# A change to a kernel

A Trainium2 kernel in raw Bass. Each change is traced through the code before it is run; then its result is given, and at the end why.

## The inputs

From the reference program:

~~~python
kernel_name = 'mk_gnn_preln_d1_gnn_r64_d209f4'
_drawn_inputs = setup_inputs
def setup_inputs(seed: int=0):
    np.random.seed(seed)
    _w = jnp.asarray
    def _rec_inputs():
        import jax
        import jax.numpy as jnp
        _gk = jax.random.key(seed)
        x = -0.0001126 + 1 * jax.random.normal(jax.random.fold_in(_gk, 1), (50000, 256), jnp.float32)
        src = jax.random.randint(jax.random.fold_in(_gk, 2), (12500,), 0, 50000, jnp.int32)
        dst = jax.random.randint(jax.random.fold_in(_gk, 3), (12500,), 0, 50000, jnp.int32)
        _o = jnp.argsort(dst, stable=True)
        src = src[_o]
        dst = dst[_o]
        edge_type_8 = jax.random.randint(jax.random.fold_in(_gk, 12), (12500,), 0, 8, jnp.int32)
        return (x, src, dst, edge_type_8)
    x, src, dst, edge_type_8 = _rec_inputs()
    def _L0_gnn_setup():
        import jax, jax.numpy as jnp
        import numpy as np
        N = 30000
        E = 9375
        FIN = 256
        FOUT = 256
        R = 8
        key = jax.random.key(seed)
        ks = jax.random.split(key, 6)
        x = jax.random.normal(ks[0], (N, FIN), dtype=jnp.float32)
        W = jax.random.normal(ks[1], (R, FIN, FOUT), dtype=jnp.float32) * (1.0 / np.sqrt(FIN))
        W_root = jax.random.normal(ks[2], (FIN, FOUT), dtype=jnp.float32) * (1.0 / np.sqrt(FIN))
        bias = jax.random.normal(ks[3], (FOUT,), dtype=jnp.float32) * 0.01
        edge_index = jax.random.randint(ks[4], (2, E), 0, N, dtype=jnp.int64)
        edge_type = jax.random.randint(ks[5], (E,), 0, R, dtype=jnp.int64)
        return {'x': x, 'W': W, 'W_root': W_root, 'bias': bias, 'edge_index': edge_index, 'edge_type': edge_type}
    _L0_gnn_all = _L0_gnn_setup()
    _L0_gnn_in = {k: v for k, v in _L0_gnn_all.items() if k in ('W', 'W_root', 'bias')}
    del _L0_gnn_all
    return {'x': x, 'src': src, 'dst': dst, 'edge_type_8': edge_type_8, 'L0_gnn_W': _L0_gnn_in['W'], 'L0_gnn_W_root': _L0_gnn_in['W_root'], 'L0_gnn_bias': _L0_gnn_in['bias']}
def setup_inputs(seed=0):
    import zlib
    import numpy as np
    out = dict(_drawn_inputs(seed))
    spreads = {}
    factors = {'L0_gnn_bias': 8.0}
    for name, (base, spread) in spreads.items():
        noise = np.random.default_rng([zlib.crc32(name.encode()), seed]).standard_normal(out[name].shape)
        drawn = base * np.exp(spread * noise) if base else spread * noise
        out[name] = jnp.asarray(drawn.astype(out[name].dtype))
    for name, factor in factors.items():
        out[name] = (out[name] * factor).astype(out[name].dtype)
    return out
~~~

## The kernel

This version passes the check below. Parts that the changes do not touch are left out, as marked.

~~~python
from contextlib import ExitStack
import concourse.bass as bass
from concourse import mybir
F32 = mybir.dt.float32
F32R = mybir.dt.float32r
BF16 = mybir.dt.bfloat16
I32 = mybir.dt.int32
ALU = mybir.AluOpType
ACT = mybir.ActivationFunctionType
AX_X = mybir.AxisListType.X
P = 128
DENSE, PAIRS = 4, 2
XRING = 9
MSLOTS, MTILES = 5, 6
ASLOTS, ATILES = 7, 4
PSLOTS = 4
# ... lines 17 to 19 left out
SORT_BLOCKS = 10
AHEAD0, AHEAD = 5, 2
BATCH = 5
RING = 2 * SORT_BLOCKS
PRE, SORT, LINK, MSG, BRIDGE, AGG, ROOT = range(7)
# ... lines 25 to 30 stand in the diff
def cdiv(a, b):
    return -(-a // b)
def wait(eng, sem, value):
# ... lines 34 to 40 stand in the diff
        self.agg = not dense and step.kind == AGG
        self.tile = None if dense else step.nth * step.edge_tiles + 2 * pair
class Step:
    def __init__(self, plan, s):
        self.s = s
        self.kind = max(k for k in range(7) if plan.first[k] <= s)
        self.nth = s - plan.first[self.kind]
        self.xslot, self.x_landed = s % XRING, 16 * (s // XRING + 1)
        self.edge_tiles = {MSG: MTILES, AGG: ATILES}.get(self.kind, 0)
        self.tiles = DENSE + self.edge_tiles
        ring = {MSG: MSLOTS, AGG: ASLOTS}.get(self.kind, 1)
        self.slot, self.turn = self.nth % ring, self.nth // ring
        self.gx = MTILES * self.slot
        self.gm = AGG_M[self.slot % ASLOTS]
class Plan:
    def __init__(self, n, f, e, r):
        self.N, self.F, self.E, self.R = n, f, e, r
        self.GROUP = P * DENSE
        self.STEPS = cdiv(n, self.GROUP)
        self.BLOCK = P - 1
        self.FULL = cdiv(e, self.BLOCK)
        self.BLOCKS = cdiv(self.FULL, ATILES) * ATILES
        self.TILES = cdiv((e + r * (P - 1)) // P, MTILES) * MTILES
        assert self.BLOCKS % SORT_BLOCKS == 0
        lengths = [PRE_STEPS, self.BLOCKS // SORT_BLOCKS, LINK_STEPS, self.TILES // MTILES, BRIDGE_STEPS,
                   self.BLOCKS // ATILES]
        lengths.append(self.STEPS - sum(lengths))
# ... lines 68 to 83 stand in the diff
        return self.steps[s] if 0 <= s < self.STEPS else None
    def job(self, n):
        return self.jobs[n] if 0 <= n < len(self.jobs) else None
def build(nc, x, src, dst, etype, W, W_root, bias, out):
    N, F = x.shape
    R = W.shape[0]
    E = src.shape[0]
    KC = F // P
    pl = Plan(N, F, E, R)
    BLOCK, BLOCKS, TILES, STEPS = pl.BLOCK, pl.BLOCKS, pl.TILES, pl.STEPS
    SORT0, LINK0, MSG0, BRIDGE0, AGG0, ROOT0 = (pl.first[k] for k in (SORT, LINK, MSG, BRIDGE, AGG, ROOT))
    COLS = TILES + BLOCKS
    MSTEPS, ASTEPS = BRIDGE0 - MSG0, ROOT0 - AGG0
# ... lines 97 to 104 stand in the diff
        def sb(name, shape, dt=F32):
            return ctx.enter_context(nc.sbuf_tensor(name, shape, dt))
        early = ExitStack()
        def pre(name, shape, dt=F32):
            return early.enter_context(nc.sbuf_tensor(name, shape, dt))
        def ps(name, shape, dt=F32):
            return ctx.enter_context(nc.psum_tensor(name, shape, dt))
        def sem(name):
            return ctx.enter_context(nc.semaphore(name))
        msgs = nc.dram_tensor("msgs", [TILES * P, F], F32, kind="Internal").ap()
        dsts = nc.dram_tensor("dsts", [BLOCKS, P], F32, kind="Internal").ap()
        wr_sb = sb("wr_sb", [P, KC, F])
        wr_a = sb("wr_a", [P, KC, F], F32R)
        wr_b = sb("wr_b", [P, KC, F], F32R)
        ident = sb("ident", [P, P])
# ... lines 120 to 125 stand in the diff
        wcol = sb("wcol", [P, BLOCKS])
        gidx = sb("gidx", [P, COLS], I32)
        midx = sb("midx", [P, BLOCKS], I32)
        oidx = sb("oidx", [P, BLOCKS], I32)
        packs_i = sb("packs_i", [1, MSTEPS], I32)
        need_i = sb("need_i", [1, 2, BLOCKS], I32)
        xr = [sb(f"xr{u}", [P, DENSE, F]) for u in range(XRING)]
        gs = sb("gs", [P, GTILES, F])
        smat = [sb(f"smat{u}", [P, ATILES, P]) for u in range(2)]
        raw = [sb(f"raw{u}", [P, DENSE + MTILES, 3]) for u in range(2)]
        std = [sb(f"std{u}", [P, DENSE + MTILES]) for u in range(2)]
        rstd = [sb(f"rstd{u}", [P, DENSE + MTILES]) for u in range(4)]
        nmean = [sb(f"nmean{u}", [P, DENSE + MTILES]) for u in range(4)]
        h = [sb(f"h{v}", [P, 2, F]) for v in range(2)]
        whole = ExitStack()
        hT = [whole.enter_context(nc.sbuf_tensor(f"hT{v}", [P, 2 * KC, P], F32)) for v in range(2)]
# ... lines 142 to 151 stand in the diff
        iota_f = pre("iota_f", [P, P])
        line_i = pre("line_i", [P, 1], I32)
        line_f = pre("line_f", [P, 1])
        types_i = pre("types_i", [P, R], I32)
        types = pre("types", [P, R])
        bias3 = pre("bias3", [P, F])
        bres = pre("bres", [P, F])
        rowd_i = pre("rowd_i", [BLOCKS, P + 1], I32)
# ... lines 160 to 179 left out
        coll = pre("coll", [P, BLOCKS])
# ... lines 181 to 183 left out
        tile_type = pre("tile_type", [1, TILES])
        packs = pre("packs", [1, 2, TILES // 2])
        need = pre("need", [1, 2, BLOCKS])
        link_col = pre("link_col", [BLOCKS, 4, R])
# ... lines 188 to 195 stand in the diff
        psT = [ps(f"psT{v}", [P, 2 * KC, P]) for v in range(2)]
        psO = [ps(f"psO{v}", [P, 2, F]) for v in range(PSLOTS)]
        psR = ps("psR", [P, 512])
        psP = ps("psP", [P, 512])
        s_fill = sem("s_fill")
        s_pool = sem("s_pool")
        s_eps = sem("s_eps")
# ... lines 203 to 208 stand in the diff
        s_warm = sem("s_warm")
        rows_made = sem("rows_made")
        s_c = sem("s_c")
        s_pp = sem("s_pp")
        s_pv = sem("s_pv")
        s_cols = sem("s_cols")
        s_lane = sem("s_lane")
        s_tile = sem("s_tile")
        s_perm = sem("s_perm")
        s_gidx = sem("s_gidx")
        s_turned = sem("s_turned")
# ... lines 220 to 227 stand in the diff
        g_in = [sem(f"g_in{u}") for u in range(MSLOTS)]
        a_in = [sem(f"a_in{t}") for t in range(ASTEPS)]
        m_in = [sem(f"m_in{u}") for u in range(ASLOTS)]
        m_out = [sem(f"m_out{u}") for u in range(MSLOTS)]
# ... lines 232 to 240 left out
        hb_ready = sem("hb_ready")
        wa_ready = sem("wa_ready")
        wb_ready = sem("wb_ready")
        prods = sem("prods")
        joins = sem("joins")
        fin_d = sem("fin_d")
        fin_e = sem("fin_e")
# ... lines 248 to 256 left out
            r0 = min(st.s * pl.GROUP, LASTROW)
            return t[r0:r0 + pl.GROUP, :].rearrange("(p j) f -> p (j f)", p=P)
        def flat(t):
# ... lines 260 to 265 stand in the diff
            if st.kind == MSG:
                return gs[:, st.gx + 2 * q:st.gx + 2 * q + 2, :]
            b = st.nth * ATILES + 2 * q
            return orow[:, b:b + 2, :]
        @block.sync
        def _(sp):
            LAST = pl.FULL - 1
            TAIL = E - (BLOCK * LAST - 1)
            def load_list(row, lst, width, signal):
                body = bass.AP(tensor=lst.tensor, offset=BLOCK - 1, ap=[[BLOCK, LAST - 1], [1, width]])
                sp.dma_start(row[1:LAST, 0:width], body).then_inc(signal, 16)
                sp.dma_start(row[0:1, 1:width], lst[0:width - 1].rearrange("(a c) -> a c", a=1)).then_inc(signal, 16)
                sp.dma_start(row[LAST:LAST + 1, 0:TAIL],
                             lst[E - TAIL:E].rearrange("(a c) -> a c", a=1)).then_inc(signal, 16)
            def load_x(s):
                sp.dma_start(flat(xr[s % XRING]), node_rows(x, pl.step(s))).then_inc(x_in[s % XRING], 16)
            sp.wait_ge(s_fill, 1)
            b1 = bias.rearrange("(a c) -> a c", a=1)
            for j in range(3):
                sp.dma_start(bias3[32 * j:32 * j + 1, :], b1).then_inc(s_bias, 16)
            sp.wait_ge(s_fill, 4)
            load_list(rowt_i, etype, P, s_ltype)
            load_x(1)
# ... lines 289 to 300 stand in the diff
            def relay(st):
                sp.wait_ge(x_out[st.xslot], st.x_landed)
                sp.sem_inc(rows_out, 1)
                if st.s + XRING < STEPS:
                    load_x(st.s + XRING)
            for st in pl.steps:
                sp.wait_ge(fin_d, PAIRS * (st.s + 1))
                if st.s == STEPS - 1:
                    relay(pl.step(st.s - 1))
                sp.dma_start(node_rows(out, st), flat(xr[st.xslot])).then_inc(x_out[st.xslot], 16)
                if st.kind == MSG:
                    sp.wait_ge(fin_e, last_edge(st))
                    sp.dma_start(msgs[st.nth * MTILES * P:(st.nth + 1) * MTILES * P, :].rearrange("(k p) f -> p k f", k=MTILES),
                                 gs[:, st.gx:st.gx + MTILES, :]).then_inc(m_out[st.slot], 16)
                if st.s == MSG0 + 1:
                    sp.wait_ge(s_dst, 1)
                    sp.dma_start(dsts[:, :], rowe[:, :]).then_inc(s_dsts, 16)
                if st.s == BRIDGE0:
                    sp.wait_ge(s_dsts, 16)
                    for t in range(2):
                        spread_dst(pl.step(AGG0 + t))
                if st.kind == AGG and st.s + 2 < ROOT0:
                    sp.wait_ge(fin_e, last_edge(st))
                    spread_dst(pl.step(st.s + 2))
                if 0 < st.s < STEPS - 1:
                    relay(pl.step(st.s - 1))
            relay(pl.step(STEPS - 1))
        @block.gpsimd
        def _(pool):
            G = nc.gpsimd
            G.memset(bias3[:, :], 0.0).then_inc(s_fill, 1)
            G.memset(rowt_i[:, :], R).then_inc(s_fill, 1)
            G.memset(rows_i[:, :], 0).then_inc(s_fill, 1)
            G.memset(rowd_i[:, :], PAD).then_inc(s_fill, 1)
            G.memset(eps[:, :], EPS).then_inc(s_eps, 1)
            G.memset(ident[:, :], 0.0).then_inc(s_pool, 1)
            G.memset(ones_all[:, :], 1.0).then_inc(s_pool, 1)
            G.memset(ones_agg[:, :], 1.0).then_inc(s_pool, 1)
            G.iota(iota_i[:, :], [[1, P]], base=0, channel_multiplier=0).then_inc(s_pool, 1)
            G.iota(types_i[:, :], [[1, R]], base=0, channel_multiplier=0).then_inc(s_pool, 1)
            G.memset(upper[:, :], 0.0).then_inc(s_pool, 1)
            G.memset(ones[:, :], 1.0).then_inc(s_pool, 1)
            G.memset(notfirst[:, :], 1.0).then_inc(s_pool, 1)
            G.iota(line_i[:, :], [[0, 1]], base=0, channel_multiplier=1).then_inc(s_line, 1)
            pool.wait_ge(s_pool, 8)
            G.affine_select(out=ident[:, :], in_=ident[:, :], compare_op=ALU.not_equal, fill=1.0,
                            base=0, pattern=[[-1, P]], channel_multiplier=1).then_inc(s_pool, 1)
            G.memset(ones_agg[:, 0:1], 0.0).then_inc(s_pool, 1)
# ... lines 349 to 363 stand in the diff
                    G.indirect_dma_start(
                        out=gs[:, st.gx + k, :], out_offset=None, in_=x[:, :],
                        in_offset=bass.IndirectOffsetOnAxis(ap=gidx[:, c:c + 1], axis=0)).then_inc(g_in[st.slot], 16)
            def gather_block(b):
                G.indirect_dma_start(
                    out=orow[:, b, :], out_offset=None, in_=x[:, :],
                    in_offset=bass.IndirectOffsetOnAxis(ap=gidx[:, TILES + b:TILES + b + 1], axis=0)
                ).then_inc(a_in[b // ATILES], 16)
            def gather_m(st):
                for k in range(ATILES):
                    c = st.nth * ATILES + k
                    G.indirect_dma_start(
                        out=gs[:, st.gm + k, :], out_offset=None, in_=msgs[:, :],
                        in_offset=bass.IndirectOffsetOnAxis(ap=midx[:, c:c + 1], axis=0)).then_inc(m_in[st.slot], 16)
            pool.wait_ge(s_gidx, 1)
            for s in range(MSG0, BRIDGE0):
                st = pl.step(s)
                wait(pool, m_out[st.slot], 16 * st.turn)
# ... lines 382 to 388 stand in the diff
                        gather_block(b)
            fetched = min(AHEAD * (MSTEPS - AHEAD0), free_after_sort)
            pool.wait_ge(fin_e, last_edge(pl.step(BRIDGE0 - 1)))
# ... lines 392 to 397 left out
            for u in range(MSLOTS):
                pool.wait_ge(m_out[u], 16 * sum(1 for i in range(MSTEPS) if i % MSLOTS == u))
            pool.sem_inc(fetches, 1)
            for t in range(ASLOTS):
                gather_m(pl.step(AGG0 + t))
            for s in range(AGG0, ROOT0):
                if s >= AGG0 + 1 and s - 1 + ASLOTS < ROOT0:
                    pool.wait_ge(fin_e, last_edge(pl.step(s - 1)))
                    pool.sem_inc(fetches, 1)
                    gather_m(pl.step(s - 1 + ASLOTS))
# ... lines 408 to 410 left out
            for b in range(pl.FULL):
                if b % ATILES == 0:
                    pool.wait_ge(fin_e, last_edge(pl.step(AGG0 + b // ATILES)))
                steps_needed = G.value_load(need_i[0:1, 1, b:b + 1], min_val=1, max_val=STEPS)
                pool.wait_ge(rows_out, steps_needed)
                pool.sem_inc(fetches, 1)
                G.indirect_dma_start(
                    out=out[:, :], out_offset=bass.IndirectOffsetOnAxis(ap=oidx[:, b:b + 1], axis=0),
# ... lines 419 to 421 left out
        def _(act):
            A = nc.scalar
            A.dma_start(flat(xr[0]), node_rows(x, pl.step(0))).then_inc(x_in[0], 16)
            A.dma_start(wr_sb[:, :, :], W_root.rearrange("(k p) f -> p k f", p=P)).then_inc(s_wr, 16)
            act.wait_ge(s_eps, 1)
            A.activation(warm[:, :], eps[:, :], ACT.Sqrt).then_inc(s_warm, 1)
            def deviations(st):
                n, u = st.tiles, st.s % 2
                act.wait_ge(stats, st.s + 1)
                A.activation(std[u][:, 0:n], raw[u][:, 0:n, 2], ACT.Sqrt, scale=1.0 / F,
                             bias=eps[:, 0:1]).then_inc(std_ready, 1)
            def norm(j):
                st, u = j.step, j.step.s % 4
                if j is st.jobs[0]:
                    act.wait_ge(ln_ready, st.s + 1)
                wait(act, turned, j.n - 1)
                for c in range(2):
                    t = 2 * j.pair + c
                    rows1 = xr[st.xslot][:, t, :] if j.dense else edge_x(st, j.pair)[:, c, :]
                    t += 0 if j.dense else DENSE
                    ins = A.activation(h[j.n % 2][:, c, :], rows1, ACT.Relu,
                                       scale=rstd[u][:, t:t + 1], bias=nmean[u][:, t:t + 1])
                ins.then_inc(normed, 1)
            def evacuate(j):
                act.wait_ge(turned, j.n + 1)
                wait(act, prods, j.n - 1)
                into = hT_a if j.split else hT
                A.activation(into[j.n % 2][:, :, :], psT[j.n % 2][:, :, :], ACT.Copy).then_inc(hT_ready, 1)
            def carry_on(j, c):
                b = j.tile + c + 1
                if b == BLOCKS:
                    return
                to = pl.step(AGG0 + b // ATILES)
                if b % ATILES == 0:
# ... lines 456 to 470 stand in the diff
            deviations(pl.step(1))
            act.wait_ge(s_wr, 16)
            A.activation(wr_a[:, :, :], wr_sb[:, :, :], ACT.Copy).then_inc(wa_ready, 1)
            for st in pl.steps:
                after_edges = st.s > 0 and pl.step(st.s - 1).kind in EDGES
                nxt, far = pl.step(st.s + 1), pl.step(st.s + 2)
                if after_edges and st.kind not in EDGES:
                    deviations(nxt)
                for i, j in enumerate(st.jobs):
                    for back_by in (2, 1):
                        old = pl.job(j.n - 1 - back_by)
# ... lines 482 to 492 stand in the diff
                    deviations(far)
        @block.vector
        def _(dve):
            V = nc.vector
            chain, pe_done = [0], [0]
            def link(ins):
                chain[0] += 1
                ins.then_inc(s_c, 1)
# ... lines 501 to 504 left out
            def to_pe(ins):
                ins.then_inc(s_pv, 1)
            def bn(st, pairs):
                for q in pairs:
                    if q == 0:
                        dve.wait_ge(x_in[st.xslot], st.x_landed)
                    if q == PAIRS:
                        if st.kind == MSG:
                            dve.wait_ge(g_in[st.slot], 16 * MTILES * (st.turn + 1))
                        else:
                            dve.wait_ge(a_in[st.nth], 16 * ATILES)
                    rows2 = xr[st.xslot][:, 2 * q:2 * q + 2, :] if q < PAIRS else edge_x(st, q - PAIRS)
                    ins = V.bn_stats(raw[st.s % 2][:, 2 * q:2 * q + 2, :].rearrange("p t c -> p (t c)"),
                                     rows2.rearrange("p t f -> p f t"))
                    if q == st.tiles // 2 - 1:
                        ins.then_inc(stats, 1)
            def scales(st):
# ... lines 522 to 525 left out
                ins = V.scalar_tensor_tensor(out=nmean[u][:, 0:n], in0=raw[st.s % 2][:, 0:n, 1], scalar=-1.0,
                                             in1=rstd[u][:, 0:n], op0=ALU.mult, op1=ALU.mult)
                if st.kind == AGG:
                    ins.then_inc(nm_ready, 1)
                    dve.wait_ge(nm_ready, st.nth + 1)
                    V.memset(rstd[u][0:1, DENSE:n], 0.0)
                    ins = V.memset(nmean[u][0:1, DENSE:n], 0.0)
                ins.then_inc(ln_ready, 1)
            def all_pairs(st):
                return range(st.tiles // 2)
            def bias_parts():
                dve.wait_ge(s_bias, 48)
                link(V.tensor_copy(bias_rows[:, :], bias3[:, :]))
                link(V.tensor_tensor(bres[:, :], bias3[:, :], bias_rows[:, :], ALU.subtract))
                V.tensor_copy(bias_rows[32:64, :], bres[32:64, :])
                link(V.tensor_copy(bias_rows[64:P, :], bres[64:P, :]))
                link(V.tensor_tensor(bres[64:P, :], bres[64:P, :], bias_rows[64:P, :], ALU.subtract))
                V.tensor_copy(bias_rows[64:P, :], bres[64:P, :]).then_inc(rows_made, 1)
            def take_types():
# ... lines 545 to 547 left out
                tb = rowt[:, :].rearrange("b (a j) -> b a j", a=1).broadcast_to([BLOCKS, R, P])
                yb = types[0:BLOCKS, :].rearrange("b (r a) -> b r a", a=1).broadcast_to([BLOCKS, R, P])
                link(V.tensor_tensor(by_type(onehot), tb, yb, ALU.is_equal))
# ... lines 551 to 553 left out
            def type_starts():
# ... lines 555 to 560 left out
                link(V.tensor_tensor(total[:, 4, :], total[:, 3, :], total[:, 2, :], ALU.subtract))
# ... lines 562 to 564 left out
            def places():
                ob = total[0:BLOCKS, 5, :].rearrange("b (r a) -> b r a", a=1).broadcast_to([BLOCKS, R, P])
# ... lines 567 to 581 left out
            def take_columns():
                from_pe()
                V.tensor_copy(coll[:, :], psP[:, 0:BLOCKS]).then_inc(s_cols, 1)
                link(V.tensor_copy(colq[:, :], psP[:, BLOCKS:2 * BLOCKS]))
                link(V.tensor_copy(cols_[:, :], psP[:, 2 * BLOCKS:3 * BLOCKS]))
            first_tasks = (take_types, rank_types, type_starts, places, own_places, take_sources, split_places, take_columns)
# ... lines 588 to 593 stand in the diff
            def take_sorted():
                dve.wait_ge(s_perm, BLOCKS)
                V.tensor_copy(gidx[:, 0:TILES], psR[:, 0:TILES]).then_inc(s_gidx, 1)
            def types_of_tiles():
# ... lines 598 to 601 left out
            def pack_types():
                from_pe()
                link(V.tensor_copy(tile_type[:, :], psP[0:1, 0:TILES]))
# ... lines 605 to 608 left out
                part = packs[:, 1, 0:MSTEPS]
                link(V.scalar_tensor_tensor(out=part, in0=three[:, 2, :], scalar=float(R * R), in1=three[:, 1, :],
                                            op0=ALU.mult, op1=ALU.add))
                link(V.scalar_tensor_tensor(out=part, in0=part, scalar=float(R * R), in1=three[:, 0, :],
                                            op0=ALU.mult, op1=ALU.add))
                V.tensor_copy(packs_i[:, :], part).then_inc(s_types, 1)
            def take_destinations():
                dve.wait_ge(s_ldst, 48)
                link(V.tensor_copy(rowd[:, :], rowd_i[:, :]))
# ... lines 618 to 620 left out
            def destination_rows():
                link(V.tensor_tensor(rowx[:, :], rowd[:, 0:P], rowd[:, 1:P + 1], ALU.is_equal))
# ... lines 623 to 626 left out
            def destination_columns():
                from_pe()
                V.tensor_copy(gidx[:, TILES:COLS], psP[:, 0:BLOCKS]).then_inc(s_turned, 1)
# ... lines 630 to 632 left out
            def same_rows():
                sb8 = rowx[:, 0:P - 1].rearrange("b (a j) -> b a j", a=1).broadcast_to([BLOCKS, R, P - 1])
# ... lines 635 to 642 left out
            def run_ends():
                link(V.tensor_copy(link_col[:, 0, :], by_type(rank)[:, :, P - 1]))
                link(V.tensor_copy(link_col[:, 1, :], by_type(back)[:, :, 1]))
                link(V.tensor_copy(link_col[:, 2, :], rowx[:, 0:1].broadcast_to([BLOCKS, R])))
# ... lines 647 to 692 left out
            msg_tasks = {0: take_destinations, 1: destination_rows, 2: destination_columns, 3: same_rows,
                         4: forward_runs, 5: backward_runs, 6: run_ends, 7: join_blocks, 8: forward_joined,
                         9: backward_joined, 10: own_counts, 11: weights, 12: take_weights, 13: steps_needed}
            def select(st):
                dve.wait_ge(d_in[st.nth % 2], 16 * (st.nth // 2 + 1))
                for k in range(ATILES):
                    b = st.nth * ATILES + k
                    ins = V.tensor_scalar(smat[st.nth % 2][:, k, :], smat[st.nth % 2][:, k, :], cold[:, b:b + 1],
                                          wcol[:, b:b + 1], ALU.is_equal, ALU.mult)
                ins.then_inc(s_ready, 1)
            def split(j):
                if j and j.split:
                    dve.wait_ge(hT_ready, j.n + 1)
                    wait(dve, prods, j.n - 1)
                    V.tensor_tensor(hT_b[j.n % 2][:, :, :], psT[j.n % 2][:, :, :], hT_a[j.n % 2][:, :, :].bitcast(F32),
                                    ALU.subtract).then_inc(hb_ready, 1)
            def finish(j):
                st, v = j.step, j.n % PSLOTS
                if j.dense:
                    dve.wait_ge(prods, j.n + 1)
# ... lines 713 to 718 stand in the diff
                    else:
                        dve.wait_ge(joins, BLOCKS)
# ... lines 721 to 726 stand in the diff
            bn(pl.step(0), range(PAIRS))
            bias_parts()
            scales(pl.step(0))
            dve.wait_ge(s_pool, 12)
            bn(pl.step(1), range(PAIRS))
            scales(pl.step(1))
            for st in pl.steps:
                nxt, far = pl.step(st.s + 1), pl.step(st.s + 2)
                after_edges = st.s > 0 and pl.step(st.s - 1).kind in EDGES
                if st.s == AGG0:
# ... lines 737 to 756 stand in the diff
                    scales(nxt)
                if st.kind == PRE:
                    first_tasks[2 * st.nth]()
                if st.s == LINK0:
                    take_sorted()
                sort = (2 * (st.s + 1 - SORT0), 2 * (st.s + 1 - SORT0) + 1) if nxt and nxt.kind == SORT else ()
                if st.kind == SORT:
                    for c in sort[:1]:
                        one_hot_tiles(c)
                if far:
                    bn(far, all_pairs(far))
                split(pl.job(st.jobs[0].n + 1))
                finish(st.jobs[0])
                if st.kind == PRE:
                    first_tasks[2 * st.nth + 1]()
                    for c in sort[:1]:
                        one_hot_tiles(c)
                if st.s == 0:
                    dve.wait_ge(wa_ready, 1)
                    V.tensor_tensor(wr_b[:, :, :], wr_sb[:, :, :], wr_a[:, :, :].bitcast(F32),
# ... lines 777 to 782 stand in the diff
                    pack_types()
                if far:
                    scales(far)
                split(pl.job(st.jobs[1].n + 1))
                finish(st.jobs[1])
                if nxt and nxt.kind == AGG:
                    select(nxt)
        @block.tensor
        def _(pe):
            MM = nc.tensor.matmul
# ... lines 793 to 796 left out
            def count_types():
                from_dve()
                rowtot = total[0:BLOCKS, 0, :]
                MM(psP[0:BLOCKS, 0:R], upper[0:BLOCKS, 0:BLOCKS], rowtot, start=True, stop=True)
                MM(psP[:, 16:16 + R], ones[0:BLOCKS, :], rowtot, start=True, stop=True).then_inc(s_pp, 1)
            def turn_rows(*rows_):
                from_dve()
                for i, row in enumerate(rows_):
                    ins = nc.tensor.transpose(psP[:, i * BLOCKS:(i + 1) * BLOCKS], row, ident[0:BLOCKS, 0:BLOCKS])
                ins.then_inc(s_pp, 1)
            def turn_types():
                from_dve()
                nc.tensor.transpose(psP[0:1, 0:TILES], tile_col[0:TILES, :], ident[0:TILES, 0:TILES]).then_inc(s_pp, 1)
            def turn_ends():
                from_dve()
                for c in range(4):
                    ins = nc.tensor.transpose(psP[0:R, c * BLOCKS:(c + 1) * BLOCKS], link_col[:, c, :],
                                              ident[0:BLOCKS, 0:BLOCKS])
                ins.then_inc(s_pp, 1)
            def turn_carries():
                from_dve()
                for c in range(2):
                    ins = nc.tensor.transpose(psR[0:BLOCKS, c * R:(c + 1) * R], carry_row[:, 4 + c, :], ident[0:R, 0:R])
                ins.then_inc(s_pp, 1)
            def turn_weights():
                from_dve()
                nc.tensor.transpose(psP[:, 0:BLOCKS], roww[:, :], ident[0:BLOCKS, 0:BLOCKS])
                nc.tensor.transpose(psP[0:1, BLOCKS:2 * BLOCKS], rowd[:, P - 1:P],
                                    ident[0:BLOCKS, 0:BLOCKS]).then_inc(s_pp, 1)
# ... lines 826 to 832 stand in the diff
                pe.wait_ge(normed, j.n + 1)
                wait(pe, hT_ready, j.n - 1)
                old = pl.job(j.n - 2)
                if old and old.split:
                    pe.wait_ge(hb_ready, old.k + 1)
                for t in range(2):
                    for k in range(KC):
                        ins = nc.tensor.transpose(psT[j.n % 2][:, t * KC + k, :], h[j.n % 2][:, t, k * P:(k + 1) * P],
                                                  ident[:, :])
                ins.then_inc(turned, 1)
# ... lines 843 to 849 stand in the diff
                v, u = j.n % PSLOTS, j.n % 2
                pe.wait_ge(hT_ready, j.n + 1)
# ... lines 852 to 872 stand in the diff
                        pe.wait_ge(wb_ready, 1)
                    if i == 2:
                        pe.wait_ge(hb_ready, j.k + 1)
                    for t in range(2):
                        for k in range(KC):
                            ins = MM(psO[v][:, t, :], left[u][:, t * KC + k, :], right[:, k, :], start=False,
                                     stop=(not j.agg and i == len(terms) - 1 and t == 1 and k == KC - 1),
                                     skip_group_check=True)
                ins.then_inc(prods, 1)
                if j.agg:
                    join(j, 0)
            def join(j, c):
                st, b = j.step, j.tile + c
                if b % ATILES == 0:
                    pe.wait_ge(s_ready, st.nth + 1)
                    pe.wait_ge(m_in[st.slot], 16 * ATILES * (st.turn + 1))
                pe.wait_ge(carry, b + 1)
                MM(psO[j.n % PSLOTS][:, c, :], smat[st.nth % 2][:, b % ATILES, :], gs[:, st.gm + b % ATILES, :],
                   start=False, stop=True, skip_group_check=True).then_inc(joins, 1)
            pe.wait_ge(s_pool, 12)
            turn(pl.job(0))
            pe.wait_ge(s_wr, 16)
            pe.wait_ge(rows_made, 1)
            types_now = []
            for st in pl.steps:
                sort = range(st.nth * SORT_BLOCKS, (st.nth + 1) * SORT_BLOCKS) if st.kind == SORT else ()
                if st.kind == MSG:
                    types_now = types_of(st)
                for b in sort[:SORT_BLOCKS // 2]:
                    permute(b)
                for i, j in enumerate(st.jobs):
                    if pl.job(j.n + 1):
                        turn(pl.job(j.n + 1))
                    product(j, types_now)
                    before = pl.job(j.n - 1)
                    if before and before.agg:
# ... lines 909 to 915 left out
                    if i == 2 and st.kind == MSG:
                        if st.nth == 2:
                            turn_rows(rowg[:, :], rowp[:, :], rowo[:, :], rowd[:, 0:P])
                        if st.nth == 7:
                            turn_ends()
                        if st.nth == 8:
                            turn_carries()
                        if st.nth == 12:
# ... lines 924 to 943 left out
~~~

## The check

Each version is built for the chip and then run in the instruction-level simulator with its race detector on. The run must end, and the outputs must be finite and agree with the reference within bounds. A version can fail by a data race, a semaphore race, a deadlock, NaN or inf, wrong values, a read of memory that it has not written, or a refusal by the build. The simulator fills memory that was never written with NaN and refuses most reads of bytes that still belong to an earlier tile.

## Change 1, to the kernel above

~~~diff
--- before.py
+++ after.py
@@ -25,6 +25,8 @@
 EDGES = (MSG, AGG)
 ORDER = {MSG: "EDEDE", AGG: "EDED"}
 SPLIT = {PRE: (), SORT: (1,), LINK: (0, 1), MSG: (0, 1), BRIDGE: (0, 1), AGG: (0, 1), ROOT: (0, 1)}
+SEEDED_EDGES = (0,)
+SEEDED = {PRE: (), SORT: (0, 1), LINK: (0, 1), MSG: (0, 1), BRIDGE: (0, 1), AGG: (0, 1), ROOT: (1,)}
 PRE_STEPS, LINK_STEPS, BRIDGE_STEPS = 4, 6, 4
 GTILES = MSLOTS * MTILES
 AGG_M = (0, 4, 8, 12, 16, 20, 24)
@@ -34,7 +36,8 @@
     if value > 0:
         eng.wait_ge(sem, value)
 class Job:
-    def __init__(self, n, step, pair, dense, number, k, split):
+    def __init__(self, n, step, pair, dense, number, k, split, b, seeded):
+        self.b, self.seeded = b, seeded
         self.n, self.step, self.pair, self.dense, self.split, self.k = n, step, pair, dense, split, k
         self.d = number if dense else None
         self.e = None if dense else number
@@ -68,16 +71,18 @@
         assert min(lengths) > 0
         self.first = [sum(lengths[:k]) for k in range(len(lengths) + 1)]
         self.steps = [Step(self, s) for s in range(self.STEPS)]
-        self.jobs, dense, edges, split = [], 0, 0, 0
+        self.jobs, dense, edges, split, seeds = [], 0, 0, 0, 0
         for st in self.steps:
             st.jobs, count = [], [0, 0]
             for c in ORDER.get(st.kind, "DD"):
                 is_dense = c == "D"
                 pair = count[is_dense]
                 count[is_dense] += 1
-                halves = pair in SPLIT[st.kind] if is_dense else True
-                j = Job(len(self.jobs), st, pair, is_dense, dense if is_dense else edges, split, halves)
+                halves = pair in SPLIT[st.kind] if is_dense else st.kind == AGG
+                j = Job(len(self.jobs), st, pair, is_dense, dense if is_dense else edges, split, halves,
+                        seeds, pair in SEEDED[st.kind] if is_dense else st.kind == AGG and pair in SEEDED_EDGES)
                 dense, edges, split = dense + is_dense, edges + (not is_dense), split + halves
+                seeds += j.seeded
                 st.jobs.append(j)
                 self.jobs.append(j)
     def step(self, s):
@@ -97,8 +102,6 @@
     LASTROW = N - pl.GROUP
     PAD = N + 10000
     FLAT = R * P
-    WPARTS = 4
-    WPART = KC * R * F // WPARTS
     assert F == 2 * P and PAD + 1 < (1 << 16) and TILES <= P and BLOCKS <= P and R == 1 << TYPE_BITS
     ctx = ExitStack()
     with ctx:
@@ -120,6 +123,8 @@
         eps = sb("eps", [P, 1])
         warm = sb("warm", [P, 1])
         bias_rows = sb("bias_rows", [P, F], BF16)
+        bias_two = sb("bias_two", [P, 2, F])
+        bias_agg = sb("bias_agg", [P, 2, F])
         ones_all = sb("ones_all", [P, P], BF16)
         ones_agg = sb("ones_agg", [P, P], BF16)
         cold = sb("cold", [P, BLOCKS])
@@ -142,10 +147,9 @@
         whole.close()
         hT_a = [sb(f"hT_a{v}", [P, 2 * KC, P], F32R) for v in range(2)]
         hT_b = [sb(f"hT_b{v}", [P, 2 * KC, P], F32R) for v in range(2)]
-        w_sb = pre("w_sb", [P, KC * R * F])
         lanes = pre("lanes", [P, RING, P])
         tiles1 = pre("tiles1", [P, RING, TILES])
-        under_sort = KC * R * F + RING * (P + TILES)
+        under_sort = RING * (P + TILES)
         upper = pre("upper", [P, P])
         ones = pre("ones", [P, P])
         iota_i = pre("iota_i", [P, P], I32)
@@ -188,8 +192,7 @@
         link_row = pre("link_row", [R, 4, BLOCKS])
         carry_row = pre("carry_row", [R, 6, BLOCKS])
         roww = pre("roww", [BLOCKS, P])
-        w_a = pre("w_a", [P, KC * R * F], F32R)
-        w_b = pre("w_b", [P, KC * R * F], F32R)
+        w_sb = pre("w_sb", [P, KC * R * F])
         early.close()
         orow = sb("orow", [P, BLOCKS, F])
         free_after_sort = under_sort // F
@@ -203,6 +206,9 @@
         s_wr = sem("s_wr")
         s_w = sem("s_w")
         s_bias = sem("s_bias")
+        s_btwo = sem("s_btwo")
+        s_lane0 = sem("s_lane0")
+        seeds = sem("seeds")
         s_ltype = sem("s_ltype")
         s_lsrc = sem("s_lsrc")
         s_ldst = sem("s_ldst")
@@ -220,8 +226,6 @@
         s_types = sem("s_types")
         s_need = sem("s_need")
         s_weights = sem("s_weights")
-        s_rounded = sem("s_rounded")
-        s_halved = sem("s_halved")
         s_line = sem("s_line")
         x_in = [sem(f"x_in{u}") for u in range(XRING)]
         x_out = [sem(f"x_out{u}") for u in range(XRING)]
@@ -260,6 +264,8 @@
             return t[:, :, :].rearrange("p a b -> p (a b)")
         def by_type(t):
             return t[:, 0:FLAT].rearrange("b (r j) -> b r j", r=R)
+        def lanes_on_dve(c):
+            return c % 8 == 7
         def last_edge(st):
             return max(j.e for j in st.jobs if not j.dense) + 1
         def edge_x(st, q):
@@ -289,12 +295,15 @@
             load_list(rows_i, src, P, s_lsrc)
             for s in range(2, 5):
                 load_x(s)
+            for t in range(2):
+                sp.dma_start(bias_two[:, t, :], b1.broadcast_to([P, F])).then_inc(s_btwo, 16)
+                sp.dma_start(bias_agg[:, t, :], b1.broadcast_to([P, F])).then_inc(s_btwo, 16)
+            load_list(rowd_i, dst, P + 1, s_ldst)
+            for s in range(5, XRING):
+                load_x(s)
             for k in range(KC):
                 sp.dma_start(w_sb[:, k * R * F:(k + 1) * R * F].rearrange("p (r o) -> p r o", r=R),
                              W[:, k * P:(k + 1) * P, :].rearrange("r p o -> p r o")).then_inc(s_w, 16)
-            for s in range(5, XRING):
-                load_x(s)
-            load_list(rowd_i, dst, P + 1, s_ldst)
             def spread_dst(st):
                 rows4 = dsts[st.nth * ATILES:(st.nth + 1) * ATILES, :].rearrange("k e -> (k e)").rearrange("(a c) -> a c", a=1)
                 sp.dma_start(flat(smat[st.nth % 2]), rows4.broadcast_to([P, ATILES * P])).then_inc(d_in[st.nth % 2], 16)
@@ -349,15 +358,12 @@
             G.affine_select(out=upper[:, :], in_=upper[:, :], compare_op=ALU.is_ge, fill=1.0,
                             base=0, pattern=[[-1, P]], channel_multiplier=1).then_inc(s_pool, 1)
             G.memset(by_type(notfirst)[:, :, 0:1], 0.0).then_inc(s_pool, 1)
-            for c in range(WPARTS):
-                pool.wait_ge(s_rounded, c + 1)
-                part = slice(c * WPART, (c + 1) * WPART)
-                G.tensor_tensor(w_b[:, part], w_sb[:, part], w_a[:, part].bitcast(F32), ALU.subtract).then_inc(s_halved, 1)
             pool.wait_ge(s_cols, 1)
             for b in range(BLOCKS):
-                wait(pool, s_perm, b + 1 - RING)
-                G.tensor_scalar(lanes[:, b % RING, :], iota_f[:, :], coll[:, b:b + 1], None,
-                                ALU.is_equal).then_inc(s_lane, 1)
+                if not lanes_on_dve(b // BATCH):
+                    wait(pool, s_perm, b + 1 - RING)
+                    G.tensor_scalar(lanes[:, b % RING, :], iota_f[:, :], coll[:, b:b + 1], None,
+                                    ALU.is_equal).then_inc(s_lane, 1)
             def gather_x(st):
                 for k in range(MTILES):
                     c = st.nth * MTILES + k
@@ -382,7 +388,6 @@
                 gather_x(st)
                 if st.nth == AHEAD0 - 1:
                     pool.wait_ge(s_turned, 3)
-                    pool.wait_ge(s_halved, WPARTS)
                     pool.sem_inc(fetches, 1)
                 if st.nth >= AHEAD0:
                     for b in range(AHEAD * (st.nth - AHEAD0), min(AHEAD * (st.nth + 1 - AHEAD0), free_after_sort)):
@@ -456,15 +461,14 @@
                     act.wait_ge(m_in[to.slot], 16 * ATILES * (to.turn + 1))
                 act.wait_ge(joins, b)
                 A.activation(gs[0:1, to.gm + b % ATILES, :], psO[j.n % PSLOTS][0:1, c, :], ACT.Copy).then_inc(carry, 1)
-            def take_message(j):
-                if j and not j.dense and not j.agg:
-                    act.wait_ge(prods, j.n + 1)
-                    A.activation(edge_x(j.step, j.pair), psO[j.n % PSLOTS][:, :, :], ACT.Copy).then_inc(fin_e, 1)
-            def round_weights(c):
-                if c == 0:
-                    act.wait_ge(s_w, 16 * KC)
-                A.activation(w_a[:, c * WPART:(c + 1) * WPART], w_sb[:, c * WPART:(c + 1) * WPART],
-                             ACT.Copy).then_inc(s_rounded, 1)
+            def seed(j):
+                if not j or not j.seeded:
+                    return
+                if j.b == 0:
+                    act.wait_ge(s_lane0, 1)
+                old = pl.job(j.n - PSLOTS)
+                act.wait_ge(fin_d if old.dense else fin_e, (old.d if old.dense else old.e) + 1)
+                A.activation(psO[j.n % PSLOTS][:, :, :], (bias_agg if j.agg else bias_two)[:, :, :], ACT.Copy).then_inc(seeds, 1)
             deviations(pl.step(0))
             for j in pl.step(0).jobs:
                 norm(j)
@@ -482,11 +486,9 @@
                         if old and old.agg:
                             carry_on(old, back_by - 1)
                     evacuate(j)
-                    take_message(pl.job(j.n - 2))
+                    seed(pl.job(j.n + 1))
                     if pl.job(j.n + 2):
                         norm(pl.job(j.n + 2))
-                    if 2 <= st.s < 4:
-                        round_weights(2 * (st.s - 2) + i)
                     if i == 0 and after_edges and st.kind in EDGES:
                         deviations(nxt)
                 if far and st.kind not in EDGES:
@@ -588,6 +590,8 @@
             def one_hot_tiles(c):
                 for b in range(c * BATCH, (c + 1) * BATCH):
                     wait(dve, s_perm, b + 1 - RING)
+                    if lanes_on_dve(c):
+                        V.tensor_scalar(lanes[:, b % RING, :], iota_f[:, :], coll[:, b:b + 1], None, ALU.is_equal)
                     ins = V.tensor_scalar(tiles1[:, b % RING, :], iota_f[:, 0:TILES], colq[:, b:b + 1], cols_[:, b:b + 1],
                                           ALU.is_equal, ALU.mult)
                 ins.then_inc(s_tile, 1)
@@ -713,6 +717,9 @@
                     rows2 = xr[st.xslot][:, 2 * j.pair:2 * j.pair + 2, :]
                     V.scalar_tensor_tensor(out=rows2, in0=psO[v][:, :, :], scalar=0.0, in1=rows2,
                                            op0=ALU.max, op1=ALU.add).then_inc(fin_d, 1)
+                elif st.kind == MSG:
+                    dve.wait_ge(prods, j.n + 1)
+                    V.tensor_copy(edge_x(st, j.pair), psO[v][:, :, :]).then_inc(fin_e, 1)
                 else:
                     if j.tile + 2 < BLOCKS:
                         dve.wait_ge(carry, j.tile + 3)
@@ -721,6 +728,9 @@
                     rows2 = edge_x(st, j.pair)
                     V.scalar_tensor_tensor(out=rows2, in0=psO[v][:, :, :], scalar=0.0, in1=rows2,
                                            op0=ALU.max, op1=ALU.add).then_inc(fin_e, 1)
+            def clear_lane():
+                dve.wait_ge(s_btwo, 64)
+                V.memset(bias_agg[0:1, :, :], 0.0).then_inc(s_lane0, 1)
             dve.wait_ge(s_pool, 5)
             link(V.tensor_copy(iota_f[:, :], iota_i[:, :]))
             link(V.tensor_copy(types[:, :], types_i[:, :]))
@@ -737,20 +747,21 @@
                     dve.wait_ge(m_in[st.slot], 16 * ATILES)
                     V.memset(gs[0:1, st.gm, :], 0.0).then_inc(carry, 1)
                 if st.kind in EDGES:
-                    pieces = list(all_pairs(far))
+                    pieces = iter(all_pairs(far))
                     for i, j in enumerate(st.jobs):
+                        last = i == len(st.jobs) - 1
                         split(pl.job(j.n + 1))
                         if i == 1 and after_edges:
                             scales(nxt)
-                        if j.dense:
+                        if j.dense or st.kind == MSG:
                             finish(j)
-                        if i < len(pieces):
-                            bn(far, pieces[i:i + 1] if i < len(st.jobs) - 1 else pieces[i:])
+                        if not last:
+                            bn(far, [q for _, q in zip(range(2 if i == len(st.jobs) - 2 else 1), pieces)])
                         if j.dense and st.kind == AGG:
                             finish(pl.job(j.n - 1))
-                        if i == 2 and nxt.kind == AGG:
+                        if i == 0 and nxt.kind == AGG:
                             select(nxt)
-                        if i == 3 and st.kind == MSG and st.nth in msg_tasks:
+                        if last and st.kind == MSG and st.nth in msg_tasks:
                             msg_tasks[st.nth]()
                     continue
                 if after_edges:
@@ -777,6 +788,8 @@
                                     ALU.subtract).then_inc(wb_ready, 1)
                 for c in sort[1:]:
                     one_hot_tiles(c)
+                if st.s == 2:
+                    clear_lane()
                 if st.s == LINK0 + 1:
                     types_of_tiles()
                 if st.s == LINK0 + 2:
@@ -826,7 +839,8 @@
             def permute(b):
                 if b % BATCH == 0:
                     pe.wait_ge(s_tile, b // BATCH + 1)
-                pe.wait_ge(s_lane, b + 1)
+                if not lanes_on_dve(b // BATCH):
+                    pe.wait_ge(s_lane, 1 + sum(1 for o in range(b) if not lanes_on_dve(o // BATCH)))
                 MM(psR[:, 0:TILES], lanes[:, b % RING, :], tiles1[:, b % RING, :],
                    start=(b == 0), stop=(b == BLOCKS - 1)).then_inc(s_perm, 1)
             def turn(j):
@@ -843,7 +857,7 @@
             def types_of(st):
                 if st.s == MSG0:
                     pe.wait_ge(s_types, 1)
-                    pe.wait_ge(s_halved, WPARTS)
+                    pe.wait_ge(s_w, 16 * KC)
                 pack = nc.tensor.value_load(packs_i[0:1, st.nth:st.nth + 1], min_val=0, max_val=(1 << TYPE_BITS * MTILES) - 1)
                 return [(pack >> (TYPE_BITS * e)) & (R - 1) for e in range(MTILES)]
             def product(j, types_now):
@@ -852,21 +866,20 @@
                 old = pl.job(j.n - PSLOTS)
                 if old:
                     pe.wait_ge(fin_d if old.dense else fin_e, (old.d if old.dense else old.e) + 1)
+                if j.seeded:
+                    pe.wait_ge(seeds, j.b + 1)
                 if not j.dense and not j.agg:
-                    for i, (left, right) in enumerate(((hT_a, w_a), (hT_a, w_b), (hT_b, w_a))):
-                        if i == 2:
-                            pe.wait_ge(hb_ready, j.k + 1)
-                        for t in range(2):
-                            r = types_now[2 * j.pair + t]
-                            for k in range(KC):
-                                ins = MM(psO[v][:, t, :], left[u][:, t * KC + k, :], right[:, bass.ds(r * F + k * R * F, F)],
-                                         start=(i == 0 and t == 0 and k == 0), stop=(i == 2 and t == 1 and k == KC - 1),
-                                         skip_group_check=True)
+                    for t in range(2):
+                        r = types_now[2 * j.pair + t]
+                        for k in range(KC):
+                            ins = MM(psO[v][:, t, :], hT[u][:, t * KC + k, :], w_sb[:, bass.ds(r * F + k * R * F, F)],
+                                     start=(t == 0 and k == 0), stop=(t == 1 and k == KC - 1), skip_group_check=True)
                     ins.then_inc(prods, 1)
                     return
-                MM(psO[v][:, :, :], (ones_agg if j.agg else ones_all)[:, :],
-                   bias_rows[:, :].rearrange("p (a f) -> p a f", a=1).broadcast_to([P, 2, F]),
-                   start=True, stop=False, skip_group_check=True)
+                if not j.seeded:
+                    MM(psO[v][:, :, :], (ones_agg if j.agg else ones_all)[:, :],
+                       bias_rows[:, :].rearrange("p (a f) -> p a f", a=1).broadcast_to([P, 2, F]),
+                       start=True, stop=False, skip_group_check=True)
                 terms = ((hT_a, wr_a), (hT_a, wr_b), (hT_b, wr_a)) if j.split else ((hT, wr_sb),)
                 for i, (left, right) in enumerate(terms):
                     if i == 1 and j.k == 0:
~~~

### Trace

1. Hunks in order.
 - Constants: SEEDED and SEEDED_EDGES added.
 - Job: gains `b` and `seeded`. Plan: MSG edges lose `split`.
 - WPARTS and WPART dropped; bias_two and bias_agg added (2 KiB each).
 - w_sb moved to the end of `early`; w_a and w_b dropped; `under_sort` shrinks.
 - Semaphores: s_btwo, s_lane0, seeds added; s_rounded, s_halved dropped.
 - SP: bias broadcasts added, loads reordered.
 - Pool: w_b work dropped; lanes chunks with c % 8 == 7 skipped.
 - ACT: take_message and round_weights dropped, `seed` added.
 - DVE: writes the skipped lanes, finishes MSG edges, clears bias_agg lane 0, respaces bn, select and msg_tasks.
 - PE: new s_lane count, s_w wait, MSG product in plain fp32, bias matmul skipped when seeded.

2. Numbers. E=12500 gives FULL=99, BLOCKS=100, TILES=108, MSTEPS=18, ASTEPS=25. PRE is steps 0 to 3, jobs 0 to 7. Job n uses bank psO[n%4], [P,2,256] fp32, exactly 2 KiB.

3. Does a seeded bank keep its seed? ScalarE writes do not touch the written bits, and a matmul without the first flag adds only where the bit is set (the Trainium skill, PSUM page, which warns that a nonzero seed is safe only there). SEEDED[PRE] is empty, so jobs 0 to 3 each open their bank with the bias matmul, `start=True` over all 512 columns and 128 partitions, which sets every bit. A seeded job has `start=False` throughout and clears nothing. An MSG job clears the bank at t=0,k=0 and sets columns 0-255; t=1,k=0 then overwrites and sets 256-511. Every bit is set again by the end of each job, so job 8, job 9 and every later seeded job add onto the seed.

4. Is the seed value right? bias_two holds the fp32 bias in every partition, where the bias matmul sums three bf16 parts. ones_agg has column 0 zero, so output partition 0 got no bias; `V.memset(bias_agg[0:1, :, :], 0.0)` gives the same. Four DMAs of 16 meet `dve.wait_ge(s_btwo, 64)` only when all have landed, and ACT waits s_lane0 before seed 0, which covers bias_two as well. A ScalarE fp32 copy from SBUF to PSUM is a legal write.

5. Can `seed` meet another access to its bank? It waits for finish of job n-4. For a dense job that finish follows prods. For an AGG edge, finish waits `carry >= tile+3`, which is ACT's own row read for c=1, itself after joins reached tile+2; the last pair waits joins 100. So PE writes, ACT row reads and DVE reads of n-4 are over. PE's product then waits `seeds >= j.b+1`; b counts seeded jobs in order and ACT seeds in job order. No unordered pair here.

6. Can ACT hang in `seed`? At job n ACT waits finish(n-3).
 - First: job 7 seeds 8 and needs finish(4) and clear_lane, both in DVE step 2. Those need ACT only up to evacuate(5) and deviations(4), issued in ACT step 2.
 - MSG: D0 is seeded at E0 and needs finish of n0-3, in the previous step.
 - AGG, jobs n0..n0+3: at n0+3 the next E0 is seeded and needs finish(n0). DVE does that at i=1 and needs the carry for c=1; ACT issues that carry at the top of n0+3, before `seed`. PE's join for it needs the carry of n0+2 and product(n0+1), whose seed was issued at n0. Finish(E1) needs the carry at n0+5; ACT's seeds at n0+4 and earlier need only finish(n0+1) or older.
 - ROOT: the first seeded job has D0 of the last AGG step as its predecessor.
 No cycle appears.

7. MSG edges: `hT[u]` shares bytes with hT_a[u], since whole.close() precedes hT_a of equal size. evacuate waits `prods >= n-1`, so job n-2, the last reader, is done whichever name it used. `split` numbering k skips these jobs, and hb_ready waits use old.k, so counts agree. w_sb is fp32 like hT, moving width 256. Nothing stale.

8. Who fills w_sb before PE reads it? Two SP DMAs, and PE waits `s_w, 16 * KC` at MSG0. Who overwrites it? orow gathers. under_sort = 20*(128+108) = 4720 words, so free_after_sort = 18; 18 blocks use 18432 of 18880 bytes, inside lanes and tiles1. Those are dead once s_gidx follows s_perm 100. nth=13 gathers 16 and 17, nth=14 an empty range. Blocks from 18 on follow `pool.wait_ge(fin_e, last_edge(pl.step(BRIDGE0 - 1)))`, which comes after every MSG product. The removed s_halved wait guarded bytes that no longer lie there. Lines 392-397 and 408-410, which issue the rest, are left out.

9. Space: the permanent tensors with orow (102400 bytes) come to about 202100 bytes per partition, against about 208 KiB usable, and `early` shrank by 32 KiB. Fits.

10. Lanes. c=7 covers blocks 35-39, slots 15-19; DVE waits s_perm 16 to 20, so permutes 15-19 have read them. Pool's next use, b=55, waits s_perm 36. PE waits s_tile 8, incremented by the chunk's last tiles1 write on the same in-order engine. At b=40 PE waits s_lane 1+35=36, and Pool's 36th increment is block 40. Chunk 15 is alike. Does DVE read coll without a wait after its own write? The VectorE page warns that its drain does not make a same-engine read safe. The coll copy is followed by linked copies and many instructions, with take_columns in step 3 and chunk 7 in step SORT0+2; DVE waits on PE's s_perm in between, and PE's lanes for those permutes came from Pool after s_cols. Ordered.

11. MSG finish: DVE waits prods n+1, then writes edge_x. ACT's norm read of those rows precedes turn and product, so it is done. fin_e has DVE as its only incrementer, in edge order; SP's store and Pool's refill hang on it and on m_out as before.

12. bn spacing: zip draws from range first, so no piece is lost. MSG with five pairs: 1,1,1,2. AGG with four: 1,1,2. Two-pair targets end at i=1. The stats increment sits on the last pair. All precede ACT's deviations in the next step.

13. select at i=0 of AGG step s waits for the spread that SP issues after fin_e of step s-1. DVE finished that step's E1 before reaching step s, and SP's other waits there are on DMAs. A stall at most. The smat slot is the one joined in s-1, free by the same fin_e. msg_tasks at i=4 still precede the next step's PE turns at i=2, and PE's turn for task 2 waits on task 1, one step back. Lines 909-943 are partly left out; what is printed agrees.

14. Weighing: no fault was met. The riskiest new access is the ScalarE seed under matmuls with `start=False`; it is closed by SEEDED[PRE] being empty, so each bank's bits are set by a full-width start first, and by `pe.wait_ge(seeds, j.b + 1)`. The forecast is a pass, with residual doubt in the omitted lines and the hand-traced carry chain.

Verdict before the run: it passes the check (chance of passing: 84 in 100).

### Result

The version passed the check.

## Why change 1 passed

A near version deadlocked:

~~~text
DeadlockException: Deadlock detected!
simulate(): machine quiescent with 6 timeline(s) still parked — deadlock:
  Core 0: ACT waits for DVE, DVE waits for ACT.
  Core 0: ACT is stuck at I-4248 (Activation, kernel.py:436): stats (Sem188) is 38 and must be >= 39. DVE I-7059 (BNStats, kernel.py:519) would add 1, but comes 17 instructions after I-7029, where DVE is stuck; 32 more instructions would add to it.
  Core 0: DVE is stuck at I-7029 (EventSemaphore, just before kernel.py:711): hT_ready (Sem195) is 126 and must be >= 127. ACT I-4251 (Activation, kernel.py:454) would add 1, but comes 2 instructions after I-4248, where ACT is stuck; 173 more instructions would add to it.
[cut]
~~~

From that version to this one:

~~~diff
--- before.py
+++ after.py
@@ -757,5 +757,5 @@
                             finish(j)
                         if not last:
-                            bn(far, [q for q, _ in zip(pieces, range(2 if i == len(st.jobs) - 2 else 1))])
+                            bn(far, [q for _, q in zip(range(2 if i == len(st.jobs) - 2 else 1), pieces)])
                         if j.dense and st.kind == AGG:
                             finish(pl.job(j.n - 1))
~~~

The place most easily broken is the redistribution of `bn` over the jobs of an edge step. `pieces` is now one shared iterator, and `zip(range(...), pieces)` asks the range first, so an exhausted range ends the zip without touching `pieces`. This is Python's rule for zip, applied to the printed code.

The near version wrote `zip(pieces, range(...))`. Each call then took one extra piece, while any was left, and dropped it. With five pairs, 1 and 3 vanish but 4 still runs, so `stats` is incremented. With two pairs, 0 runs and 1 is lost, and with it `ins.then_inc(stats, 1)`.

The first two-pair target of an edge step is BRIDGE0 = 4+10+6+18 = 38. Its increment is the 39th, exactly what the message lacks: "38 and must be >= 39". ACT waits in `deviations(nxt)` of step 37 at job 125, before `evacuate(126)`. DVE waits hT_ready 127 in `split(pl.job(j.n + 1))`, before the later BNStats I-7059. The message's 32 further adders fit too: of the 60 steps 38 to 97, targets 38, 39 and 44 to 68 lose theirs, leaving 33, I-7059 included.

The kernel before the change sliced a list, which loses nothing. The seeded PSUM sums also hold, because SEEDED[PRE] is empty and the full-width `start=True` matmul sets the bits first.

The trace in hindsight. The forecast was right. Step 12 decided it: "zip draws from range first, so no piece is lost", with the splits 1,1,1,2 and 1,1,2, which recount correctly. Step 3 closes the other large risk, the nonzero seed, from the skill page's rule on written bits. One small slip, in step 6: "needs finish of n0-3, in the previous step" fails on the first MSG step, where n0 = 40 and job 37 belongs to step 18, two back; the conclusion stands. A second slip, in step 13: "SP's other waits there are on DMAs" overlooks `sp.wait_ge(fin_d, PAIRS * (st.s + 1))`, a wait on DVE in the same iteration; DVE reaches that count within step s-1, so no cycle follows. Steps 8 and 13 touch left-out lines and say so; step 10's coll read is argued partly from distance. The pass settles these for the simulator only; a chip was not run.

To carry over. When a list slice becomes a shared iterator consumed in portions, check which argument zip advances first, and count by hand whether the last element, the one carrying the semaphore increment, reaches its use rather than being drawn and dropped, for every length of the list.
